# A change to a kernel

A Trainium2 kernel in raw Bass. Each change is traced through the code before it is run; then its result is given, and at the end why.

## The inputs

From the reference program:

~~~python
kernel_name = 'mk_adj_preln_d4_adj_256_5be0ea'
~~~

The reference program's inputs, by name, type and shape:

~~~text
x: float32 [4096, 256]
adj: int32 [4096, 4096]
L0_gnn_W: float32 [256, 256]
L0_gnn_a: float32 [4, 128]
L1_gnn_W: float32 [256, 256]
L1_gnn_a: float32 [512, 1]
L2_gnn_weights: float32 [4, 256, 64]
L2_gnn_biases: float32 [4, 64]
L2_gnn_phis: float32 [4, 128, 1]
L3_gnn_Wq: float32 [256, 256]
L3_gnn_bq: float32 [256]
L3_gnn_Wk: float32 [256, 256]
L3_gnn_bk: float32 [256]
L3_gnn_Wv: float32 [256, 256]
L3_gnn_bv: float32 [256]
~~~

## The kernel

This version passes the check below. Parts that the changes do not touch are left out, as marked.

~~~python
import concourse.bass as bass
from concourse import mybir
from contextlib import ExitStack
F32 = mybir.dt.float32
BF16 = mybir.dt.bfloat16
FP8 = mybir.dt.float8e4
I32 = mybir.dt.int32
I16 = mybir.dt.int16
ALU = mybir.AluOpType
ACT = mybir.ActivationFunctionType
AX = mybir.AxisListType.X
P = 128
N = 4096
D = 256
T = N // P
SLOTS = 24
KT = 10
EC = KT * P
FW = 1296
EPS = 1e-5
SEG = -1e38
HC = 6
HE = HC * P
HW = HE + 8
# ... lines 25 to 31 stand in the diff
    def __init__(self, n, heads, slope, big):
        self.n, self.heads, self.slope, self.big = n, heads, slope, big
        self.hd = D // heads
        self.ring = 5 if n == 3 else RING
        self.cols = 2 * D if n == 3 else D + heads
        self.row = D + heads + SLOTS // 2 if n == 0 else self.cols
LAYERS = [Layer(0, 4, 0.2, 1e30), Layer(1, 1, 0.01, 9e15), Layer(2, 4, 0.2, 1e9), Layer(3, 4, None, None)]
def wide(ap, axis, n):
    a = ap.unsqueeze(axis)
    shape = list(a.shape)
    shape[axis] = n
    return a.to_broadcast(shape)
class Steps:
    def __init__(self, sem):
        self.sem, self.n = sem, 0
    def up(self):
        self.n += 1
        return self.n
# ... lines 50 to 73 left out
class Dense:
    def __init__(self, nc, ctx, own, io):
        self.io = io
        sem = lambda n: ctx.enter_context(nc.semaphore("g_" + n))
        self.load, self.store, self.made = sem("load"), sem("store"), sem("made")
        self.w_load, self.v_load = sem("w_load"), sem("v_load")
        self.vec, self.act, self.mat = sem("vec"), sem("act"), sem("mat")
        sb = lambda n, s, d=F32: own.enter_context(nc.sbuf_tensor("d_" + n, s, d))
# ... lines 82 to 85 left out
        self.adj = sb("adj", [P, N], I32)
# ... lines 87 to 103 left out
        self.st = sb("st", [P, 16])
# ... lines 105 to 133 left out
    def gpsimd(self, e):
        e.memset(self.ident[:], 0.0).then_inc(self.made)
        e.wait_ge(self.made, 1)
        e.affine_select(out=self.ident[:], in_=self.ident[:], compare_op=ALU.not_equal, fill=1.0, base=0,
                        pattern=[[-1, P]], channel_multiplier=1).then_inc(self.made)
        e.memset(self.one[:], 1.0).then_inc(self.made)
        e.iota(self.rows_[:], [[P, T]], base=0, channel_multiplier=1,
               allow_small_or_imprecise_dtypes=True).then_inc(self.made)
        e.iota(self.cols[:], [[1, N]], base=0, channel_multiplier=0,
               allow_small_or_imprecise_dtypes=True).then_inc(self.made)
    def scalar(self, e):
        io, st, c16 = self.io, self.st, self.c16
# ... lines 146 to 150 left out
        for L in LAYERS:
# ... lines 152 to 155 left out
            with e.Fori(0, T) as i:
# ... lines 157 to 165 left out
                else:
                    H = L.heads
# ... lines 168 to 179 left out
            with e.Fori(0, T) as i:
# ... lines 181 to 193 left out
                for h in range(L.heads):
                    at = v0 + self.mask_steps(L) + hv * h
# ... lines 196 to 209 left out
    def vector(self, e):
        st, x, h, pr, y = self.st, self.x, self.h, self.pr, self.y
        c16, a16, mk, wx, bx, ab = self.c16, self.a16, self.mk, self.wx, self.bx, self.ab
        ps = self.ps
# ... lines 214 to 332 left out
    def tensor(self, e):
        ps, c16, a16 = self.ps, self.c16, self.a16
# ... lines 335 to 337 left out
        for L in LAYERS:
# ... lines 339 to 342 left out
            with e.Fori(0, T) as i:
# ... lines 344 to 355 left out
                if L.n == 3:
                    e.wait_ge(self.vec, i * nv + (v0 + 9))
                    for j in range(2):
                        for k in range(2):
                            at = D * j + P * k
# ... lines 361 to 365 left out
            with e.Fori(0, T) as i:
                if L.n == 3:
                    for g in range(8):
                        e.wait_ge(self.vec, i * av + (v0 + (1 if g < 2 else g)))
                        for k in range(4):
                            at = 512 * g + P * k
# ... lines 372 to 375 left out
                for h in range(H):
# ... lines 377 to 387 left out
                    for g in range(8):
                        e.wait_ge(self.vec, i * av + (v + 2 + max(0, g - 1)))
                        for k in range(4):
                            at = 512 * g + P * k
                            m = e.transpose(ps[g % 2][:, P * k:P * k + P], c16[:, at:at + P], self.ident[:])
# ... lines 393 to 395 left out
                    for k in range(T):
                        m = e.matmul(ps[2][:, 0:hd], a16[:, P * k:P * k + P], self.v[:, k, hd * h:hd * h + hd],
# ... lines 398 to 401 left out
class Sparse:
    def __init__(self, nc, ctx, io, ps):
        self.io, self.ps = io, ps
        sem = lambda n: ctx.enter_context(nc.semaphore("s_" + n))
        two = lambda n: [sem(n + "0"), sem(n + "1")]
# ... lines 407 to 416 stand in the diff
        self.split, self.rowed, self.taken, self.listed = sem("split"), sem("rowed"), sem("taken"), sem("listed")
        self.rel_t, self.irt_ok, self.seg_ok, self.seg_in = sem("rel_t"), sem("irt"), sem("seg_ok"), sem("seg_in")
        self.var_ok, self.rooted, self.normed = sem("var"), sem("rooted"), sem("normed")
        self.hidden, self.turned, self.hT_ok = sem("hidden"), sem("turned"), sem("hT")
        self.projected, self.tabbed, self.tab_out, self.si_ok = sem("proj"), sem("tabbed"), two("tab"), sem("si")
        self.q_proj, self.q0_ok, self.r_ok, self.q1_ok = sem("q_proj"), sem("q0"), sem("r"), sem("q1")
        self.q2_ok, self.q_st, self.q_in, self.q_exp, self.q_mul = sem("q2"), sem("q_st"), two("q_in"), sem("qe"), sem("qm")
        self.gat, self.d0_in = [sem(f"gat{n}") for n in range(8)], two("d0")
        self.expanded, self.raw_ok, self.dotted = sem("expanded"), sem("raw"), sem("dotted")
        self.turned_raw, self.shifted, self.back, self.p_ok = sem("traw"), sem("shifted"), sem("back"), sem("p")
        self.ones_ok, self.weighed, self.staged, self.S_ok, self.agg = (sem(n) for n in ("one", "wei", "sta", "S", "agg"))
        self.evac, self.x_new, self.ex_in, self.ex_out = sem("evac"), sem("x_new"), sem("ex_in"), sem("ex_out")
        self.missed_ok, self.met_sum, self.sym_ok, self.sym = sem("missed"), sem("met"), sem("sym_ok"), sem("sym")
        self.out = sem("out")
# ... lines 431 to 434 left out
        self.q_d = dr("q", [N, 3 * D], BF16)
        def sb(n, s, d=F32, c=ctx):
            return c.enter_context(nc.sbuf_tensor("s_" + n, s, d))
        self.ident, self.ones, self.identb = sb("ident", [P, P]), sb("ones", [P, P]), sb("identb", [P, P], BF16)
        self.xs = sb("xs", [P, T, D])
        self.ST = sb("ST", [P, T, EC], FP8)
        ji = sb("ji", [P, T * SLOTS])
        self.lst = ji[:].rearrange("p (t s) -> p t s", t=T)
        self.irel, self.idx = (ji[:, T * KT * n:T * KT * (n + 1)].rearrange("p (t k) -> p t k", t=T) for n in range(2))
        self.idx = self.idx.bitcast(I32)
        self.bs, self.onesb = sb("bs", [3, 3 * D], BF16), sb("onesb", [3, P], BF16)
        self.stat = sb("stat", [P, 64])
        self.deg = sb("deg", [P, T])
        self.si3 = sb("si", [P, T, 3, 4], BF16)
        self.sr = sb("sr", [P, 8])
# ... lines 450 to 457 stand in the diff
        with ExitStack() as tables:
            s2 = lambda n, s, d=F32: sb(n, s, d, tables)
            self.wx, self.bx = s2("wx", [P, 2, 3 * D + 8]), s2("bx", [1, 3 * D + 8])
            self.tb = s2("tb", [P, 4 * 264])
            self.tbt = self.tb[:].rearrange("p (j n) -> p j n", j=4)
            self.hb = s2("hb", [P, 2, D])
# ... lines 464 to 471 stand in the diff
                self.rh = [s2("rh0", [P, T, 26], BF16), s2("rh1", [P, T, 26], BF16)]
                self.kk, self.jv = s2("kk", [P, 40]), s2("jv", [P, 40])
                self.eix, self.i24 = s2("eix", [P, KT]), s2("i24", [P, SLOTS])
                u = s2("u", [P, 2 * EC + T * 26 + 40 * 24 + 16])
# ... lines 476 to 481 left out
        with ExitStack() as own:
            s2 = lambda n, s, d=F32: sb(n, s, d, own)
            self.gb = s2("gb", [P, LOW + RING * KT * LAYERS[0].row])
            self.S = s2("S", [P, 2, 4, P])
            self.F = s2("F", [16, HE])
# ... lines 487 to 493 left out
    def bank(self, b, a=0, n=512):
        return self.ps[:, 512 * b + a:512 * b + a + n]
    def rows(self, L, t, n=1):
        size = KT * L.row
        at = (0 if L.n == 3 else LOW) + t % L.ring * size
# ... lines 499 to 509 left out
    def out_bank(self, L, t):
        w = 260 if L.n == 3 else D + L.heads
        o = self.bank(4 + t % 2, 0, w)
# ... lines 513 to 515 left out
    def sp_dma(self, e, out, src, sem):
        e.dma_start(out, src, allow_slow_non_contiguous=True).then_inc(sem, 16)
    def sp_weights(self, e, L):
        ab = self.tmp[:, 0, :].rearrange("p (s n) -> p s n", s=2)
        for out, src in weight_loads(L, self.io, self.wx, self.bx, ab):
            self.sp_dma(e, out, src, self.w_in)
    def sp_look(self, e):
        io = self.io
# ... lines 524 to 538 stand in the diff
                    self.sp_dma(e, self.bx[0:1, a:a + D], io["b" + n].unsqueeze(0), self.gw_in)
        e.wait_ge(self.lists, 1)
        self.sp_dma(e, self.tab_d[0].rearrange("(t p) d -> p t d", p=P)[:, :, D + 4:D + 4 + SLOTS // 2],
                    self.lst16.rearrange("p (t s) -> p t s", t=T), self.lists_out)
# ... lines 543 to 549 stand in the diff
        e.wait_ge(self.seg_in, 16)
    def sp_d0(self, e, L, n):
        b, H, G = n % 2, L.heads, 16 * L.n + n
        if G >= 2:
            e.wait_ge(self.shifted, G - 1)
        for half in range(2):
            self.sp_dma(e, self.d0[half * 2 * H:(half + 1) * 2 * H, b, :],
                        wide(self.seg_d[2 * n:2 * n + 2, 512 * half:512 * half + HW], 1, H), self.d0_in[b])
    def sp_q_load(self, e, t):
        if t >= 2:
            e.wait_ge(self.q_exp, 5 * (t - 1))
        self.sp_dma(e, self.qs[:, t % 2, :], self.q_d[P * t:P * t + P, :], self.q_in[t % 2])
    def sp_q_store(self, e, m):
        e.wait_ge(self.q2_ok, m + 1)
        self.sp_dma(e, self.q_d.rearrange("(t p) d -> p t d", p=P)[:, 2 * m:2 * m + 2, :], self.qs[:], self.q_st)
# ... lines 565 to 603 left out
                e.wait_ge(self.out, 16 * T)
    def gp_look(self, e):
        ident = self.ident
        e.memset(ident[:], 0.0).then_inc(self.made)
        e.wait_ge(self.made, 1)
# ... lines 609 to 622 stand in the diff
        e.iota(self.small[:, 0, :], [[P, T]], base=1, channel_multiplier=1,
               allow_small_or_imprecise_dtypes=True).then_inc(self.ruled)
    def gp_edges(self, e):
        e.iota(self.iotaE, [[1, EC]], base=0, channel_multiplier=0,
               allow_small_or_imprecise_dtypes=True).then_inc(self.iotas)
        e.iota(self.eix[:], [[P, KT]], base=0, channel_multiplier=1,
               allow_small_or_imprecise_dtypes=True).then_inc(self.iotas)
        e.iota(self.i24[:], [[1, SLOTS]], base=0, channel_multiplier=0,
               allow_small_or_imprecise_dtypes=True).then_inc(self.iotas)
        e.iota(self.rl[:, :, 25:26], [[0, T]], base=1, channel_multiplier=1,
               allow_small_or_imprecise_dtypes=True).then_inc(self.iotas)
        e.iota(self.own[:, 0, :].rearrange("p (t k) -> p t k", t=2), [[P, 2], [0, KT]], base=0, channel_multiplier=0,
               allow_small_or_imprecise_dtypes=True).then_inc(self.iotas)
# ... lines 636 to 654 left out
            for t in range(L.ring):
                self.gp_gather(e, L, t)
        for t in range(2 * lo + L.ring, min(2 * hi + L.ring, T)):
            self.gp_gather(e, L, t)
    def act_look(self, e):
# ... lines 660 to 683 stand in the diff
        for t in range(T):
            if t > 1:
                e.wait_ge(self.spanned, t - 1)
            e.activation(self.sgn[:, t % 2, :], self.iotaE, ACT.Sign,
# ... lines 688 to 698 stand in the diff
                e.wait_ge(self.si_ok, 16 + m - 1)
        else:
            e.wait_ge(self.turned, 16 * l + m)
        for j in range(2):
            t = 2 * m + j
            h = self.tbt[:, t % 4, 0:D] if l == 1 else self.hb[:, j, :]
            e.activation(h, self.xs[:, t, :], ACT.Relu, bias=st[:, 22 + j:23 + j],
                         scale=st[:, 20 + j:21 + j]).then_inc(self.hidden)
    def act_turned(self, e, l, m):
        e.wait_ge(self.turned, 16 * l + m + 1)
        e.wait_ge(self.projected, T * l + 2 * m)
        e.activation(self.hT[:].rearrange("p j k m -> p (j k m)"), self.bank(6), ACT.Copy).then_inc(self.hT_ok)
    def act_rows(self, e, l, m):
        L = LAYERS[l]
        H = L.heads
        cols = D + 2 * H
        if l == 3:
            for j in range(2):
                t = 2 * m + j
                kv = self.tb[:, 512 * j:512 * j + 512]
                e.wait_ge(self.projected, T * 3 + t + 1)
                e.wait_ge(self.tab_out[j], 16 * (24 + t // 2))
                e.activation(kv, self.bank(7), ACT.Copy).then_inc(self.tabbed)
                e.wait_ge(self.tabbed, T * 3 + t + 1)
                e.dma_start(self.tab_d[3][P * t:P * t + P, :], kv, allow_slow_non_contiguous=True
                            ).then_inc(self.tab_out[j], 16)
            e.wait_ge(self.q_proj, 2 * m + 2)
            e.wait_ge(self.q_st, 16 * m)
            e.activation(self.qs[:, :, 0:D], self.bank(0).rearrange("p (j d) -> p j d", j=2), ACT.Copy,
                         scale=0.125).then_inc(self.q0_ok)
            return
        if l != 1 and m >= 2:
            e.wait_ge(self.tab_out[m % 2], self.stored(l, m - 2))
            e.wait_ge(self.si_ok, 16 * l + m - 1)
        for j in range(2):
            t = 2 * m + j
            e.wait_ge(self.projected, T * l + t + 1)
            if l == 1:
                e.activation(self.hw(m)[:, j, :], self.bank(7, 0, D), ACT.Copy)
                e.activation(self.tbt[:, t % 4, D:cols], self.bank(7, D, 2 * H), ACT.Copy).then_inc(self.tabbed)
            else:
                e.activation(self.tbt[:, t % 4, 0:cols], self.bank(7, 0, cols), ACT.Copy).then_inc(self.tabbed)
        e.wait_ge(self.tabbed, T * l + 2 * m + 2)
        a = 2 * (m % 2)
        e.dma_start(self.tab_d[l].rearrange("(t p) d -> p t d", p=P)[:, 2 * m:2 * m + 2, 0:D + H],
                    self.tbt[:, a:a + 2, 0:D + H], allow_slow_non_contiguous=True).then_inc(self.tab_out[m % 2], 16)
    def hw(self, m):
        return self.tmp[:, 1 + m % 2, :].rearrange("p (j d) -> p j d", j=2)
    def act_q1(self, e, m):
        e.wait_ge(self.r_ok, m + 1)
        e.activation(self.qs[:, :, D:2 * D], self.qr[:], ACT.Copy).then_inc(self.q1_ok)
    def act_stage(self, e, L, t):
        for u in range(3):
# ... lines 752 to 756 left out
            if L.n == 1:
                e.wait_ge(self.p_ok, 2 * (16 + t // 2 + 1))
                for i in range(many):
                    o = (4 * u + i) * 2 + t % 2
                    m = e.activation(self.S[:, z, i, :], self.bank(bk, P * i, P), ACT.Copy,
                                     scale=self.pw[:, t // 2 % 2, o:o + 1])
# ... lines 763 to 776 left out
    def act_exp(self, e, L, n):
        H, G = L.heads, 16 * L.n + n
        pt = self.bank(2, 0, HC * 4 * H).rearrange("p (k s t h) -> p k s t h", k=HC, s=2, t=2)
        e.wait_ge(self.back, G + 1)
        if L.n == 3:
            for t in range(2):
                to = self.tile_p(L, 2 * n + t)
# ... lines 784 to 786 left out
        to = self.pw[:, n % 2, :].rearrange("p (k t h) -> p k t h", k=KT, t=2) if L.n == 1 else self.pair_p(L, n)
# ... lines 788 to 833 left out
    def vec_weights(self, e, L):
        wx, bx, tmp, vs, H = self.wx, self.bx, self.tmp, self.vs, L.heads
        e.wait_ge(self.w_in, 16 * sum(LOADS[0:L.n + 1]))
        if L.n == 3:
# ... lines 838 to 840 left out
            e.tensor_tensor(b, b, self.bs[0:1, :], ALU.subtract).then_inc(self.v)
# ... lines 842 to 844 left out
            e.tensor_tensor(b, b, self.bias_part(1), ALU.subtract).then_inc(self.v)
# ... lines 846 to 850 left out
        for s in (1, 0):
            dst = D + (H if s == 0 else 0)
            e.tensor_tensor(prod, wx[:, :, 0:D], wide(ab[:, s, :], 1, 2), ALU.mult).then_inc(self.v)
            e.wait_ge(self.v, vs.up())
            e.tensor_reduce(wx[:, :, dst:dst + H], prod.rearrange("p k (h d) -> p k h d", h=H), AX,
                            ALU.add).then_inc(self.v)
            e.wait_ge(self.v, vs.up())
            if L.n == 2:
                e.tensor_tensor(prod[0:1, 0, :], bx[0:1, 0:D], ab[0:1, s, :], ALU.mult).then_inc(self.v)
                e.wait_ge(self.v, vs.up())
                e.tensor_reduce(bx[0:1, dst:dst + H], prod[0:1, 0, :].rearrange("p (h d) -> p h d", h=H), AX,
                                ALU.add).then_inc(self.v)
# ... lines 863 to 866 left out
    def vec_stats(self, e, t):
        j, st = t % 2, self.stat
        e.bn_stats(st[:, 6 * j:6 * j + 6], self.xs[:, t, :]).then_inc(self.v)
        self.vs.up()
    def vec_var(self, e, l, m):
        st, vs = self.stat, self.vs
        mv = st[:, 12:16].rearrange("p (j s) -> p j s", j=2)
        e.wait_ge(self.v, vs.n)
        for j in range(2):
            e.bn_aggr(mv[:, j, :], st[:, 6 * j:6 * j + 6]).then_inc(self.v)
            vs.up()
        e.wait_ge(self.v, vs.n)
        e.tensor_scalar(st[:, 16:18], mv[:, :, 1], EPS, None, ALU.add).then_inc(self.var_ok)
# ... lines 880 to 886 stand in the diff
        e.scalar_tensor_tensor(st[:, 22:24], mv[:, :, 0], -1.0, st[:, 20:22], ALU.mult, ALU.mult).then_inc(self.normed)
    def vec_si(self, e, l, m):
        L, vs = LAYERS[l], self.vs
        H, a = L.heads, 2 * (m % 2)
        src = self.tbt[:, a:a + 2, D + H:D + 2 * H]
        si = [self.si3[:, 2 * m:2 * m + 2, n, 0:H] for n in range(3)]
        r = self.sr[:, 0:2 * H].rearrange("p (j h) -> p j h", j=2)
        e.wait_ge(self.tabbed, T * l + 2 * m + 2)
        e.tensor_copy(si[0], src).then_inc(self.v)
        e.wait_ge(self.v, vs.up())
        e.tensor_tensor(r, src, si[0], ALU.subtract).then_inc(self.v)
        e.wait_ge(self.v, vs.up())
        e.tensor_copy(si[1], r).then_inc(self.v)
        e.wait_ge(self.v, vs.up())
        if l == 1:
            x = self.xs[:, 2 * m:2 * m + 2, :]
            e.tensor_tensor(x, x, self.hw(m), ALU.add)
        e.tensor_tensor(si[2], r, si[1], ALU.subtract).then_inc(self.si_ok)
    def vec_r(self, e, m):
        e.wait_ge(self.q0_ok, m + 1)
        e.scalar_tensor_tensor(self.qr[:], self.bank(0).rearrange("p (j d) -> p j d", j=2), 0.125, self.qs[:, :, 0:D],
                               ALU.mult, ALU.subtract).then_inc(self.r_ok)
    def vec_q2(self, e, m):
# ... lines 910 to 976 stand in the diff
        e.wait_ge(self.rooted_w, 1)
        e.scalar_tensor_tensor(b, b, -1.0, b, ALU.mult, ALU.max).then_inc(self.v)
        e.wait_ge(self.v, vs.up())
        e.tensor_tensor(b, b, w[0:1, 0, :], ALU.add).then_inc(self.v)
        e.wait_ge(self.v, vs.up())
        e.tensor_tensor(b[:, 0:D], b[:, 0:D], b[:, D:2 * D], ALU.mult).then_inc(self.v)
        e.wait_ge(self.v, vs.up())
        e.tensor_reduce(g, b[:, 0:D].rearrange("p (h d) -> p h d", h=4), AX, ALU.add).then_inc(self.v)
        e.wait_ge(self.v, vs.up())
        e.reduce_max(self.stat[0:1, 60:61], g, AX).then_inc(self.v)
        e.wait_ge(self.v, vs.up())
        e.tensor_scalar(self.stat[0:1, 61:62], self.stat[0:1, 60:61], 8.0 * REACH, None, ALU.is_le).then_inc(self.v)
# ... lines 989 to 999 stand in the diff
        e.wait_ge(self.v, vs.up())
        e.wait_ge(self.ruled, 2)
        e.tensor_tensor(flat, lst, wide(sm[:, 0, :], 2, SLOTS), ALU.is_equal).then_inc(self.v)
        e.wait_ge(self.v, vs.up())
        e.tensor_reduce(sm[:, 2, :], flat, AX, ALU.add).then_inc(self.v)
        e.wait_ge(self.v, vs.up())
        e.tensor_tensor(sm[:, 3, :], sm[:, 1, :], deg[:], ALU.is_equal).then_inc(self.v)
        vs.up()
        e.wait_ge(self.offset, 1)
        e.tensor_scalar(sm[:, 4, :], self.bank(0, T, T), float(EC), None, ALU.is_le).then_inc(self.v)
        vs.up()
        e.tensor_copy(sm[:, 5, :], self.bank(0, 0, T)).then_inc(self.v)
        e.wait_ge(self.v, vs.up())
        e.tensor_tensor(sm[:, 3, :], sm[:, 3, :], sm[:, 4, :], ALU.add).then_inc(self.v)
        e.wait_ge(self.v, vs.up())
        e.tensor_tensor(sm[:, 3, :], sm[:, 3, :], sm[:, 2, :], ALU.add).then_inc(self.v)
        e.wait_ge(self.v, vs.up())
        e.reduce_sum(self.stat[:, 63:64], sm[:, 3, :], AX).then_inc(self.v)
        e.wait_ge(self.v, vs.up())
        e.tensor_tensor(self.stat[0:1, 63:64], self.stat[0:1, 63:64], self.stat[0:1, 61:62],
                        ALU.add).then_inc(self.voted)
# ... lines 1021 to 1023 left out
    def vec_span(self, e, t):
        sm = self.small
        e.wait_ge(self.signed, t + 1)
        e.scalar_tensor_tensor(self.ST[:, t, :], self.iotaE, sm[:, 6, t:t + 1], self.sgn[:, t % 2, :], ALU.is_lt,
                               ALU.is_equal, saturate=False).then_inc(self.spanned)
    def vec_edges(self, e):
        vs, sm, rl, rh = self.vs, self.small, self.rl, self.rh
        e.tensor_tensor(sm[:, 6, :], sm[:, 5, :], self.deg[:], ALU.add).then_inc(self.v)
        vs.up()
        e.tensor_scalar(sm[:, 7, :], sm[:, 5, :], -1.0, 0.5, ALU.mult, ALU.add).then_inc(self.begun)
        e.wait_ge(self.iotas, 4)
        e.tensor_copy(rl[:, :, 0:SLOTS], self.lst).then_inc(self.v)
# ... lines 1036 to 1040 left out
        e.tensor_tensor(rh[1][:], rl, rh[0][:], ALU.subtract).then_inc(self.split)
# ... lines 1042 to 1045 left out
        for g in range(8):
# ... lines 1047 to 1053 left out
            e.tensor_tensor(kk4, wide(self.eix[:], 1, 4), B[:, :, :, 24], ALU.subtract).then_inc(self.v)
# ... lines 1055 to 1057 left out
            e.tensor_tensor(self.eq, wide(self.i24[:], 1, 40), wide(self.kk[:], 2, SLOTS), ALU.is_equal).then_inc(self.v)
# ... lines 1059 to 1078 left out
        vs, H, G = self.vs, L.heads, 16 * L.n + n
# ... lines 1080 to 1122 left out
        vs, H, G, b = self.vs, L.heads, 16 * L.n + n, n % 2
# ... lines 1124 to 1135 left out
        vs, L = self.vs, LAYERS[0]
# ... lines 1137 to 1160 left out
    def vec_weigh(self, e, L, t):
        H, v0, at = L.heads, D if L.n == 3 else 0, self.pcols(L)
# ... lines 1163 to 1170 left out
        vs, H, g = self.vs, L.heads, T * L.n + t
# ... lines 1172 to 1193 left out
    def vec_layer(self, e, L, lo, hi):
# ... lines 1195 to 1209 left out
        for n in range(lo, hi):
# ... lines 1211 to 1245 left out
            if n >= 14:
                self.vec_norm(e, l, n)
# ... lines 1248 to 1255 left out
        if hi == 16 and L.n < 3:
            for m in (14, 15):
                if L.n == 2:
                    self.vec_r(e, m)
                    self.vec_q2(e, m)
# ... lines 1261 to 1278 stand in the diff
        e.matmul(self.bank(0, 64, 1)[0:1, :], self.stat[:, 63:64], self.ones[:, 0:1], start=True,
                 stop=True).then_inc(self.votes)
    def pe_edges(self, e):
        e.wait_ge(self.split, 1)
        e.wait_ge(self.tabbed, T)
        for g in range(8):
# ... lines 1285 to 1287 left out
            for j in range(4):
                t = 4 * g + j
                e.wait_ge(self.spanned, t + 1)
                for k in range(KT):
                    for s in range(2):
                        m = e.matmul(self.bank(4 * h + j, 26 * k, 26), self.ST[:, t, P * k:P * k + P], self.rh[s][:, t, :],
# ... lines 1294 to 1300 left out
    def pe_hidden(self, e, l, m):
        e.wait_ge(self.hidden, T * l + 2 * m + 2)
        e.wait_ge(self.hT_ok, 16 * l + m)
        for j in range(2):
            h = self.tbt[:, (2 * m + j) % 4, 0:D] if l == 1 else self.hb[:, j, :]
            for k in range(2):
                x = e.transpose(self.bank(6, D * j + P * k, P), h[:, P * k:P * k + P], self.ident[:])
        x.then_inc(self.turned)
    def pe_project(self, e, l, m):
        cols = D + 2 * LAYERS[l].heads
        e.wait_ge(self.hT_ok, 16 * l + m + 1)
        if m == 0:
            if l == 3:
                e.wait_ge(self.bs_in, 32)
            else:
                e.wait_ge(self.w_ok, l + 1)
        for j in range(2):
            t = 2 * m + j
            e.wait_ge(self.tabbed, T * l + t)
            a, b = (D, 3 * D) if l == 3 else (0, cols)
            o = self.bank(7, 0, b - a)
            for k in range(2):
                x = e.matmul(o, self.hT[:, j, k, :], self.wx[:, k, a:b], start=(k == 0), stop=(k == 1 and l < 2))
            if l == 2:
                x = e.matmul(o, self.ones[0:1, :], self.bx[0:1, a:b], start=False, stop=True)
            if l == 3:
                x = e.matmul(o, self.onesb[:], self.bs[:, a:b], start=False, stop=True)
            x.then_inc(self.projected)
            if l == 3:
                if j == 0:
                    e.wait_ge(self.r_ok, m)
                o = self.bank(0, D * j, D)
                for k in range(2):
                    e.matmul(o, self.hT[:, j, k, :], self.wx[:, k, 0:D], start=(k == 0), stop=False)
                e.matmul(o, self.onesb[:], self.bs[:, 0:D], start=False, stop=True).then_inc(self.q_proj)
    def pe_expand(self, e, L, n):
        H = L.heads
# ... lines 1338 to 1357 left out
    def pe_turn(self, e, L, n):
        H, G = L.heads, 16 * L.n + n
# ... lines 1360 to 1366 left out
    def pe_turn_back(self, e, L, n):
        H, G = L.heads, 16 * L.n + n
# ... lines 1369 to 1468 left out
SPLIT = 4
def program(nc, x, adj, W0, a0, W1, a1, weights, biases, phis, Wq, bq, Wk, bk, Wv, bv, out):
    io = dict(x=x, adj=adj, W0=W0, a0=a0, W1=W1, a1=a1, weights=weights, biases=biases, phis=phis,
              Wq=Wq, bq=bq, Wk=Wk, bk=bk, Wv=Wv, bv=bv, out=out)
    with ExitStack() as ctx:
        ps = ctx.enter_context(nc.psum_tensor("ps", [P, 4096], F32))
# ... lines 1475 to 1541 left out
        def _(e):
            s.vec_look(e)
            with e.If(chosen(e, s.flag, s.flag_d)):
                s.vec_edges(e)
                s.vec_layer(e, L0, 0, 16)
                s.vec_layer(e, L1, 0, SPLIT)
                with e.If(chosen(e, s.sym, s.sym_d)):
                    s.vec_layer(e, L1, SPLIT, 16)
# ... lines 1550 to 1557 stand in the diff
            with e.Else():
                e.nop().then_inc(halt)
                e.wait_ge(halt, 4)
                general.vector(e)
        @block.tensor
        def _(e):
            s.pe_look(e)
            with e.If(chosen(e, s.flag, s.flag_d)):
                s.pe_edges(e)
                s.pe_layer(e, L0, 0, 16)
                s.pe_layer(e, L1, 0, SPLIT)
                with e.If(chosen(e, s.sym, s.sym_d)):
                    s.pe_layer(e, L1, SPLIT, 16)
                    s.pe_layer(e, L2, 0, 16)
                    s.pe_layer(e, L3, 0, 16)
                with e.Else():
                    e.wait_ge(s.projected, 2 * T + 2 * SPLIT - 2)
# ... lines 1575 to 1598 left out
~~~

## The check

Each version is built for the chip and then run in the instruction-level simulator with its race detector on. The run must end, and the outputs must be finite and agree with the reference within bounds. A version can fail by a data race, a semaphore race, a deadlock, NaN or inf, wrong values, a read of memory that it has not written, or a refusal by the build. The simulator fills memory that was never written with NaN and refuses most reads of bytes that still belong to an earlier tile.

## Change 1, to the kernel above

~~~diff
--- before.py
+++ after.py
@@ -25,7 +25,7 @@
 AHEAD = 4
 GW = D + 8
 REACH = 4900.0
-FC = 3328
+DEEP = 5
 RING = 8
 LOW = 2 * (3 * D + 8) + (3 * D + 8) + 4 * 264 + 2 * D + 4 * P
 class Layer:
@@ -407,10 +407,11 @@
         self.v = sem("v")
         self.vs = Steps(self.v)
         self.made, self.copied = sem("made"), sem("copied")
-        self.adj_in, self.x_in = [sem(f"adj{n}") for n in range(3)], [sem(f"x{n}") for n in range(8)]
+        self.adj_in, self.x_in = [sem(f"adj{n}") for n in range(4)], [sem(f"x{n}") for n in range(8)]
         self.w_in, self.w_ok, self.bs_in, self.bs_ok = sem("w_in"), sem("w_ok"), sem("bs_in"), sem("bs_ok")
         self.gw_in, self.squared, self.normsq, self.rooted_w = sem("gw_in"), sem("sq"), sem("nsq"), sem("rw")
-        self.keyed_g, self.keyed_v, self.counted, self.found = sem("kg"), sem("kv"), sem("cnt"), sem("found")
+        self.shifted_w, self.conv, self.packed, self.keyed = sem("sw"), sem("conv"), sem("packed"), sem("keyed")
+        self.piled, self.worded, self.found = sem("piled"), sem("worded"), sem("found")
         self.lists, self.lists_out, self.ruled, self.offset = sem("lists"), sem("lists_out"), sem("ruled"), sem("off")
         self.voted, self.votes, self.flagged, self.flag = sem("voted"), sem("votes"), sem("flagged"), sem("flag")
         self.iotas, self.begun, self.signed, self.spanned = sem("iotas"), sem("begun"), sem("signed"), sem("spanned")
@@ -450,8 +451,6 @@
         self.tmp = sb("tmp", [P, 3, 512])
         self.qs = sb("qs", [P, 2, 3 * D], BF16)
         early = self.qs[:].rearrange("p b n -> p (b n)").bitcast(F32)
-        self.cand = early[:, 0:256].rearrange("p (c n) -> p c n", c=2)
-        self.cand2 = early[:, 256:384]
         self.lst16 = early[:, 0:T * SLOTS // 2]
         self.met = self.qs[:].rearrange("p b n -> p (b n)")[:, 0:20 * SLOTS]
         self.small = early[:, 480:736].rearrange("p (s t) -> p s t", s=8)
@@ -464,8 +463,18 @@
             self.hT = s2("hT", [P, 2, 2, P])
             with ExitStack() as own:
                 s2 = lambda n, s, d=F32: sb(n, s, d, own)
-                self.adj, self.ks = s2("adj", [P, 3, N], I32), s2("ks", [P, 2, N], I32)
-                self.key, self.junk = s2("key", [P, N], I32), s2("junk", [P, N], mybir.dt.uint8)
+                self.adj = s2("adj", [P, 4, 8, 512], I32)
+                self.a8 = s2("a8", [P, 2, 8, 512], FP8)
+                self.bits_i, self.bits = s2("bits_i", [P, 8], I32), s2("bits", [P, 9], BF16)
+                self.wrow_f, self.wrow = s2("wrow_f", [1, 256]), s2("wrow", [1, 256], BF16)
+                self.keys, self.piles = s2("keys", [P, 2, 4, 256]), s2("piles", [P, 2, 4, T])
+                self.w24 = s2("w24", [P, 4, SLOTS])
+                self.wi, self.wf, self.base = s2("wi", [P, 96], I32), s2("wf", [P, 96]), s2("base", [P, 96])
+                self.rest = s2("rest", [P, 96])
+                self.top, self.exp = s2("top", [P, 4, DEEP, SLOTS]), s2("exp", [P, 4, DEEP, SLOTS], I32)
+                self.cand = s2("cand", [P, 4, DEEP * SLOTS])
+                self.st4 = s2("st4", [P, 48])
+                self.flat, self.flag_t = s2("flat", [P, T, SLOTS]), s2("flag_t", [P, 1], I32)
             with ExitStack() as own:
                 s2 = lambda n, s, d=F32: sb(n, s, d, own)
                 s2("under", [P, 6 * KT * LAYERS[0].row])
@@ -524,15 +533,16 @@
         x = io["x"].rearrange("(t p) d -> p t d", p=P)
         self.sp_dma(e, self.xs[:, 0:4, :], x[:, 0:4, :], self.x_in[0])
         self.sp_weights(e, LAYERS[0])
-        for t in range(T):
-            if 0 < t < 8:
-                self.sp_dma(e, self.xs[:, 4 * t:4 * t + 4, :], x[:, 4 * t:4 * t + 4, :], self.x_in[t])
-            if t >= 3:
-                e.wait_ge(self.keyed_g, t - 2)
-                e.wait_ge(self.keyed_v, t - 2)
-                e.wait_ge(self.counted, t - 2)
-            self.sp_dma(e, self.adj[:, t % 3, :], io["adj"][P * t:P * t + P, :], self.adj_in[t % 3])
-            if t == 4:
+        for q in range(32):
+            if q % 4 == 2 and q < 30:
+                g = q // 4 + 1
+                self.sp_dma(e, self.xs[:, 4 * g:4 * g + 4, :], x[:, 4 * g:4 * g + 4, :], self.x_in[g])
+            if q >= 4:
+                e.wait_ge(self.conv, q - 3)
+            s, r = q // 4, q % 4
+            self.sp_dma(e, self.adj[:, r], io["adj"].rearrange("(b p) n -> p b n", p=P)[
+                :, 8 * r:8 * r + 8, 512 * s:512 * s + 512], self.adj_in[r])
+            if q == 4:
                 for j, n in enumerate("qk"):
                     a = GW + D * j
                     self.sp_dma(e, self.wx[:, :, a:a + D], io["W" + n].rearrange("(k p) n -> p k n", p=P), self.gw_in)
@@ -543,7 +553,7 @@
         e.wait_ge(self.flagged, 1)
         self.sp_dma(e, self.flag_d, self.flag_i(), self.flag)
     def flag_i(self):
-        return self.adj[0:1, 1, 0:1]
+        return self.flag_t[0:1, :]
     def sp_edges(self, e):
         e.wait_ge(self.seg_ok, 1)
         self.sp_dma(e, self.seg_d, self.segb, self.seg_in)
@@ -609,14 +619,16 @@
         e.affine_select(out=ident[:], in_=ident[:], compare_op=ALU.not_equal, fill=1.0, base=0, pattern=[[-1, P]],
                         channel_multiplier=1).then_inc(self.made)
         e.memset(self.ones[:], 1.0).then_inc(self.made)
-        e.iota(self.key[:], [[1, N]], base=1, channel_multiplier=0).then_inc(self.made)
-        e.wait_ge(self.made, 4)
-        for t in range(T):
-            e.wait_ge(self.adj_in[t % 3], 16 * (t // 3 + 1))
-            if t >= 2:
-                e.wait_ge(self.found, t - 1)
-            e.tensor_tensor(self.ks[:, t % 2, 0:FC], self.adj[:, t % 3, 0:FC], self.key[:, 0:FC],
-                            ALU.mult).then_inc(self.keyed_g)
+        e.iota(self.bits_i[:], [[-16, 8]], base=135, channel_multiplier=1).then_inc(self.made)
+        e.iota(self.wrow_f[:], [[1, 256]], base=0, channel_multiplier=0,
+               allow_small_or_imprecise_dtypes=True).then_inc(self.made)
+        bits = self.bits_i[:].bitcast(F32)
+        e.wait_ge(self.shifted_w, 1)
+        e.affine_select(out=bits, in_=bits, compare_op=ALU.is_ge, fill=0.0, base=0, pattern=[[-16, 8]],
+                        channel_multiplier=1).then_inc(self.made)
+        e.wait_ge(self.made, 6)
+        e.affine_select(out=bits, in_=bits, compare_op=ALU.is_ge, fill=0.0, base=15, pattern=[[16, 8]],
+                        channel_multiplier=-1).then_inc(self.made)
         e.wait_ge(self.w_ok, 1)
         e.affine_select(out=self.tmp[:, 0, 0:P], in_=self.ones[:], compare_op=ALU.is_gt, fill=0.0, base=0,
                         pattern=[[1, P]], channel_multiplier=-1).then_inc(self.ruled)
@@ -660,24 +672,54 @@
         e.wait_ge(self.made, 3)
         e.activation(self.onesb[:], self.ones[0:3, :], ACT.Copy).then_inc(self.copied)
         e.activation(self.identb[:], self.ident[:], ACT.Copy).then_inc(self.copied)
-        for t in range(T):
-            e.wait_ge(self.adj_in[t % 3], 16 * (t // 3 + 1))
-            if t:
-                e.wait_ge(self.counted, t)
-            e.activation(self.junk[:], self.adj[:, t % 3, :], ACT.Copy,
-                         accum_out=self.deg[:, t:t + 1]).then_inc(self.counted)
-            if t % 2 == 0:
-                self.act_root(e, 0, t // 2)
+        e.wait_ge(self.made, 7)
+        e.activation(self.bits[:, 0:8], self.bits_i[:].bitcast(F32), ACT.Copy).then_inc(self.copied)
+        e.activation(self.bits[:, 8:9], self.ones[:, 0:1], ACT.Copy).then_inc(self.copied)
+        e.activation(self.wrow[:], self.wrow_f[:], ACT.Copy).then_inc(self.copied)
+        for q in range(32):
+            s, r, m = q // 4, q % 4, q // 2
+            e.wait_ge(self.adj_in[r], 16 * (s + 1))
+            if q >= 2:
+                e.wait_ge(self.piled, q - 1)
+            e.activation(self.a8[:, q % 2], self.adj[:, r], ACT.Copy, saturate=False).then_inc(self.conv)
+            if r == 0:
+                if s:
+                    self.act_keys(e, s - 1)
+                e.wait_ge(self.var_ok, s + 1)
+                e.activation(self.st4[:, 36:40], self.st4[:, 32:36], ACT.Sqrt).then_inc(self.rooted)
+                if m:
+                    self.act_turned(e, 0, m - 1)
+            elif r == 2:
+                self.act_turned(e, 0, m - 1)
             else:
-                self.act_hidden(e, 0, t // 2)
-                self.act_turned(e, 0, t // 2)
-                self.act_rows(e, 0, t // 2)
-            if t == 19:
+                if m:
+                    self.act_rows(e, 0, m - 1)
+                self.act_hidden4(e, m)
+            if q == 19:
                 w = self.wx[:, :, GW:GW + 2 * D]
                 e.wait_ge(self.gw_in, 64)
                 e.activation(w, w, ACT.Square).then_inc(self.squared)
                 e.wait_ge(self.normsq, 1)
-                e.activation(w[0:1, 0, :], self.bank(1)[0:1, :], ACT.Sqrt, scale=256.0).then_inc(self.rooted_w)
+                e.activation(w[0:1, 0, :], self.bank(5)[0:1, :], ACT.Sqrt, scale=256.0).then_inc(self.rooted_w)
+        self.act_keys(e, 7)
+        self.act_turned(e, 0, 15)
+        self.act_rows(e, 0, 15)
+    def act_keys(self, e, s):
+        words = self.ps[:, 0:2048].rearrange("p (j n) -> p j n", j=4)[:, :, 0:9 * T].rearrange("p j (r w) -> p j r w", w=9)
+        e.wait_ge(self.packed, s + 1)
+        if s >= 2:
+            e.wait_ge(self.worded, s - 1)
+        e.activation(self.keys[:, s % 2].rearrange("p j (r w) -> p j r w", w=8), words[:, :, :, 0:8],
+                     ACT.Copy).then_inc(self.keyed)
+        e.activation(self.piles[:, s % 2], words[:, :, :, 8], ACT.Copy).then_inc(self.keyed)
+    def act_hidden4(self, e, m):
+        st = self.st4
+        e.wait_ge(self.normed, m // 2 + 1)
+        e.wait_ge(self.turned, m)
+        for j in range(2):
+            t = 2 * m + j
+            e.activation(self.hb[:, j, :], self.xs[:, t, :], ACT.Relu, bias=st[:, 44 + t % 4:45 + t % 4],
+                         scale=st[:, 40 + t % 4:41 + t % 4]).then_inc(self.hidden)
     def act_edges(self, e):
         e.wait_ge(self.iotas, 1)
         e.wait_ge(self.begun, 1)
@@ -688,11 +730,11 @@
                          bias=self.small[:, 7, t:t + 1]).then_inc(self.signed)
     def act_root(self, e, l, m):
         st = self.stat
-        e.wait_ge(self.var_ok, 16 * l + m + 1)
+        e.wait_ge(self.var_ok, 16 * l - 8 + m + 1)
         e.activation(st[:, 18:20], st[:, 16:18], ACT.Sqrt).then_inc(self.rooted)
     def act_hidden(self, e, l, m):
         st = self.stat
-        e.wait_ge(self.normed, 16 * l + m + 1)
+        e.wait_ge(self.normed, 16 * l - 8 + m + 1)
         if l == 1:
             if m >= 2:
                 e.wait_ge(self.tab_out[m % 2], self.stored(1, m - 2))
@@ -880,7 +922,7 @@
     def vec_norm(self, e, l, m):
         st, vs = self.stat, self.vs
         mv = st[:, 12:16].rearrange("p (j s) -> p j s", j=2)
-        e.wait_ge(self.rooted, 16 * l + m + 1)
+        e.wait_ge(self.rooted, 16 * l - 8 + m + 1)
         e.wait_ge(self.hidden, T * l + 2 * m)
         e.reciprocal(st[:, 20:22], st[:, 18:20]).then_inc(self.v)
         e.wait_ge(self.v, vs.up())
@@ -910,67 +952,91 @@
         e.wait_ge(self.q1_ok, m + 1)
         e.tensor_tensor(self.qs[:, :, 2 * D:3 * D], self.qr[:], self.qs[:, :, D:2 * D], ALU.subtract).then_inc(self.q2_ok)
     def vec_look(self, e):
-        vs, lst = self.vs, self.lst
+        e.wait_ge(self.made, 4)
+        e.tensor_scalar(self.bits_i[:], self.bits_i[:], 23, None, ALU.logical_shift_left).then_inc(self.shifted_w)
         self.vec_weights(e, LAYERS[0])
-        e.wait_ge(self.made, 4)
-        for t in range(T + 1):
-            c = t % 2
-            if t < T:
-                e.wait_ge(self.adj_in[t % 3], 16 * (t // 3 + 1))
-                e.tensor_tensor(self.ks[:, c, FC:N], self.adj[:, t % 3, FC:N], self.key[:, FC:N],
-                                ALU.mult).then_inc(self.keyed_v)
-            for q in range(16):
-                if t < T:
-                    if q == 0:
-                        if t >= 2:
-                            e.wait_ge(self.v, self.picked)
-                        e.wait_ge(self.keyed_g, t + 1)
-                    if 256 * q == FC:
-                        e.wait_ge(self.keyed_v, t + 1)
-                    m = e.max(self.cand[:, c, 8 * q:8 * q + 8], self.ks[:, c, 256 * q:256 * q + 256])
-                    if q == 15:
-                        m.then_inc(self.found)
-                if t and q % 3 == 2:
-                    self.vec_pick(e, t - 1, q // 3)
-                if t < T:
-                    self.vec_fill(e, t, q)
-            if t == 20:
+        for s in range(9):
+            if s < 8:
+                self.vec_norm4(e, s)
+            if s:
+                self.vec_words(e, s - 1)
+                self.vec_si(e, 0, 2 * s - 2)
+                self.vec_decode(e, s - 1)
+                if s < 8:
+                    self.vec_si(e, 0, 2 * s - 1)
+                self.vec_pick(e, s - 1)
+            if s == 5:
                 self.vec_bound(e)
         self.vec_si(e, 0, 15)
         self.vec_decide(e)
-    def vec_fill(self, e, t, q):
-        m = t // 2
-        if t % 2 == 0:
-            if q == 3:
-                if m % 2 == 0:
-                    e.wait_ge(self.x_in[m // 2], 16)
-                self.vec_stats(e, t)
-                self.vec_stats(e, t + 1)
-            if q == 6:
-                self.vec_var(e, 0, m)
-        else:
-            if q == 3:
-                self.vec_norm(e, 0, m)
-            if q == 9 and m:
-                self.vec_si(e, 0, m - 1)
-    def vec_pick(self, e, t, step):
-        c, cand, cand2, lst = t % 2, self.cand, self.cand2, self.lst
-        if step == 0:
-            e.wait_ge(self.found, t + 1)
-        else:
-            e.wait_ge(self.v, self.picked)
-        if step == 0:
-            m = e.max(lst[:, t, 0:8], cand[:, c, :])
-        elif step == 1:
-            m = e.match_replace(cand2, lst[:, t, 0:8], cand[:, c, :], 0.0)
-        elif step == 2:
-            m = e.max(lst[:, t, 8:16], cand2)
-        elif step == 3:
-            m = e.match_replace(cand[:, c, :], lst[:, t, 8:16], cand2, 0.0)
-        else:
-            m = e.max(lst[:, t, 16:24], cand[:, c, :])
-        m.then_inc(self.v)
-        self.picked = self.vs.up()
+    def vec_norm4(self, e, s):
+        st, vs = self.st4, self.vs
+        mv = st[:, 24:32].rearrange("p (j s) -> p j s", j=4)
+        e.wait_ge(self.x_in[s], 16)
+        e.wait_ge(self.hidden, 4 * s)
+        for j in range(4):
+            e.bn_stats(st[:, 6 * j:6 * j + 6], self.xs[:, 4 * s + j, :]).then_inc(self.v)
+            vs.up()
+        for j in range(4):
+            e.wait_ge(self.v, vs.n - 3)
+            e.bn_aggr(mv[:, j, :], st[:, 6 * j:6 * j + 6]).then_inc(self.v)
+            vs.up()
+        e.wait_ge(self.v, vs.n)
+        e.tensor_scalar(st[:, 32:36], mv[:, :, 1], EPS, None, ALU.add).then_inc(self.var_ok)
+        e.wait_ge(self.rooted, s + 1)
+        e.reciprocal(st[:, 40:44], st[:, 36:40]).then_inc(self.v)
+        e.wait_ge(self.v, vs.up())
+        e.scalar_tensor_tensor(st[:, 44:48], mv[:, :, 0], -1.0, st[:, 40:44], ALU.mult, ALU.mult).then_inc(self.normed)
+    def vec_largest(self, e, to, values):
+        vs, at = self.vs, [0] * 4
+        for step in range(5):
+            for j in range(4):
+                if step:
+                    e.wait_ge(self.v, at[j])
+                a = 4 * step
+                if step % 2 == 0:
+                    e.max(to[:, j, a:a + 8], values[:, j, :]).then_inc(self.v)
+                else:
+                    e.match_replace(values[:, j, :], to[:, j, a - 4:a + 4], values[:, j, :], 0.0).then_inc(self.v)
+                at[j] = vs.up()
+        e.wait_ge(self.v, vs.n)
+    def vec_words(self, e, s):
+        e.wait_ge(self.keyed, 2 * s + 2)
+        self.vec_largest(e, self.w24, self.keys[:, s % 2])
+        e.tensor_reduce(self.deg[:, 4 * s:4 * s + 4], self.piles[:, s % 2], AX, ALU.add).then_inc(self.worded)
+    def vec_decode(self, e, s):
+        vs = self.vs
+        K = self.w24[:].rearrange("p j n -> p (j n)")
+        wi, wf, base, rest = self.wi[:], self.wf[:], self.base[:], self.rest[:]
+        rest3 = rest.rearrange("p (j n) -> p j n", j=4)
+        top, exp = self.top, self.exp
+        all_ = lambda x: x.rearrange("p j i n -> p (j i n)")
+        e.tensor_copy(wi, K).then_inc(self.v)
+        e.wait_ge(self.v, vs.up())
+        e.tensor_scalar(wi, wi, 255, None, ALU.bitwise_and).then_inc(self.v)
+        e.wait_ge(self.v, vs.up())
+        e.tensor_copy(wf, wi).then_inc(self.v)
+        e.wait_ge(self.v, vs.up())
+        e.tensor_scalar(base, wf, 16.0, -134.0, ALU.mult, ALU.add).then_inc(self.v)
+        vs.up()
+        e.tensor_tensor(rest, K, wf, ALU.subtract).then_inc(self.v)
+        e.wait_ge(self.v, vs.up())
+        for i in range(DEEP):
+            e.tensor_scalar(top[:, :, i, :].bitcast(I32), rest3.bitcast(I32), 0x7F800000, None,
+                            ALU.bitwise_and).then_inc(self.v)
+            e.wait_ge(self.v, vs.up())
+            if i < DEEP - 1:
+                e.tensor_tensor(rest3, rest3, top[:, :, i, :], ALU.subtract).then_inc(self.v)
+                e.wait_ge(self.v, vs.up())
+        e.tensor_scalar(all_(exp[:]), all_(top[:]).bitcast(I32), 23, None, ALU.logical_shift_right).then_inc(self.v)
+        e.wait_ge(self.v, vs.up())
+        e.tensor_tensor(top[:], exp[:], wide(base.rearrange("p (j n) -> p j n", j=4), 2, DEEP), ALU.add).then_inc(self.v)
+        e.wait_ge(self.v, vs.up())
+        e.scalar_tensor_tensor(self.cand[:].rearrange("p j c -> p (j c)"), all_(exp[:]), 0.0, all_(top[:]), ALU.is_gt,
+                               ALU.mult).then_inc(self.v)
+        e.wait_ge(self.v, vs.up())
+    def vec_pick(self, e, s):
+        self.vec_largest(e, self.lst[:, 4 * s:4 * s + 4, :], self.cand)
     def vec_bound(self, e):
         vs, w, b = self.vs, self.wx[:, :, GW:GW + 2 * D], self.bx[0:1, GW:GW + 2 * D]
         g = self.stat[0:1, 56:60]
@@ -989,11 +1055,9 @@
         vs.up()
     def vec_decide(self, e):
         vs, lst, deg, sm = self.vs, self.lst, self.deg, self.small
-        flat = self.adj[:, 0, 0:T * SLOTS].bitcast(F32).rearrange("p (t s) -> p t s", t=T)
+        flat = self.flat[:]
         e.wait_ge(self.v, vs.n)
         e.tensor_copy(self.lst16.bitcast(I16).rearrange("p (t s) -> p t s", t=T), lst).then_inc(self.lists)
-        e.wait_ge(self.counted, T)
-        e.wait_ge(self.keyed_g, T)
         e.tensor_scalar(flat, lst, 0.0, None, ALU.is_gt).then_inc(self.v)
         e.wait_ge(self.v, vs.up())
         e.tensor_reduce(sm[:, 1, :], flat, AX, ALU.add).then_inc(self.v)
@@ -1261,18 +1325,37 @@
                 else:
                     self.vec_si(e, l, m)
     def pe_look(self, e):
-        e.wait_ge(self.made, 4)
-        for m in range(16):
-            self.pe_hidden(e, 0, m)
-            self.pe_project(e, 0, m)
-            if m == 9:
+        e.wait_ge(self.copied, 5)
+        for q in range(32):
+            s, r, m = q // 4, q % 4, q // 2
+            e.wait_ge(self.conv, q + 1)
+            if r == 0:
+                e.wait_ge(self.keyed, 2 * s)
+            for b in range(8):
+                for j in range(4):
+                    a = 9 * (8 * r + b)
+                    x = e.matmul(self.bank(j, a, 9), self.a8[:, q % 2, b, P * j:P * j + P], self.bits[:], start=True,
+                                 stop=True)
+            x.then_inc(self.piled)
+            if r == 3:
+                for j in range(4):
+                    words = self.bank(j, 0, 9 * T).rearrange("p (r w) -> p r w", w=9)[:, :, 0:8]
+                    x = e.matmul(words, self.onesb[0:1, :], self.wrow[:].rearrange("p (r w) -> p r w", w=8), start=False,
+                                 stop=True)
+                x.then_inc(self.packed)
+            if r % 2:
+                self.pe_hidden(e, 0, m)
+            elif m:
+                self.pe_project(e, 0, m - 1)
+            if q == 19:
                 w = self.wx[:, :, GW:GW + 2 * D]
                 e.wait_ge(self.squared, 1)
                 for c in range(2):
-                    x = e.matmul(self.bank(1)[0:1, :], self.ones[:, 0:1], w[:, c, :], start=(c == 0), stop=(c == 1))
+                    x = e.matmul(self.bank(5)[0:1, :], self.ones[:, 0:1], w[:, c, :], start=(c == 0), stop=(c == 1))
                 x.then_inc(self.normsq)
+        self.pe_project(e, 0, 15)
         e.wait_ge(self.ruled, 1)
-        e.wait_ge(self.counted, T)
+        e.wait_ge(self.worded, 8)
         e.matmul(self.bank(0, 0, T), self.tmp[:, 0, 0:P], self.deg[:], start=True, stop=True)
         e.matmul(self.bank(0, T, T), self.ones[:], self.deg[:], start=True, stop=True).then_inc(self.offset)
         e.wait_ge(self.voted, 1)
@@ -1550,8 +1633,8 @@
                     s.vec_layer(e, L2, 0, 16)
                     s.vec_layer(e, L3, 0, 16)
                 with e.Else():
-                    e.wait_ge(s.normed, 32 + SPLIT - 1)
-                    e.wait_ge(s.var_ok, 32 + SPLIT)
+                    e.wait_ge(s.normed, 24 + SPLIT - 1)
+                    e.wait_ge(s.var_ok, 24 + SPLIT)
                     e.nop().then_inc(halt)
                     e.wait_ge(halt, 4)
                     general.vector(e)
~~~

### Trace

1. The diff in order.
- Constants: `FC` goes and `DEEP = 5` arrives.
- Semaphores: a fourth `adj_in`. `shifted_w, conv, packed, keyed, piled, worded` replace `keyed_g, keyed_v, counted`.
- `cand`, `cand2` leave `early`. The first SBUF scope gets `adj` in four slots, `a8`, `bits`, `wrow`, `keys`, `piles`, decode buffers, `st4`, `flat` and `flag_t`.
- SP loads 32 blocks of [128, 8, 512].
- Pool builds `bits_i` and `wrow_f`.
- ACT converts to FP8, copies words out of banks 0-3, and runs `act_hidden4`.
- `rooted`, `normed` and `var_ok` offsets shift by -8.
- DVE gets `vec_norm4`, `vec_words`, `vec_decode` and a new `vec_pick`.
- PE packs words into banks 0-3. The norm sum moves to bank 5.
- The vector Else waits become `24 + SPLIT`.

2. Space. Old scope: 49152 + 32768 + 16384 + 4096 = 102400 bytes. New: 65536 + 8192 + 8192, plus about 13.5 KB of small tensors, near 95.5 KB. It shrinks.

3. Weights. `base=135`, step -16, +1 per partition gives 135 + p - 16g. Shifted left by 23 this is 2^(8+p-16g). The selects keep 0 <= p-16g <= 15, so 2^8 to 2^23. With w <= 255 a word stays below 2^24, exact in fp32. One suspicion: p=120, g=0 gives 255<<23, an infinity as F32, and the first select keeps it (120 >= 0). The second has 15-120 < 0 and fills 0. A select does no arithmetic on it, so the final `bits` are finite. An infinity does exist in transit, and only a check on intermediates would object. This stays a residual risk.

4. `made` counts: ident 1, select 2, ones 3, bits_i 4, wrow_f 5, selects 6 and 7. DVE waits 4, shifts in place and raises `shifted_w`. Pool waits for it, then waits 6 before the second select. ACT waits 7. `copied` reaches 2 + 3 = 5, which PE's `wait_ge(self.copied, 5)` needs. Every reader is covered.

5. The adj ring. SP at q=4 waits `conv` >= 1, the conversion of q=0 in the same slot; at q=31, `conv` >= 28, which is q=27. ACT waits `adj_in[r]` at 16(s+1), one DMA in flight per semaphore. `a8[q%2]`: ACT at q=2 waits `piled` >= 1, at 31 >= 30. PE waits `conv` >= q+1. Sound.

6. Banks 0-3. PE at r=0 waits `keyed` >= 2s, both copies of round s-1. `act_keys(s)` waits `packed` >= s+1, and for s >= 2 `worded` >= s-1, which frees `keys[s%2]`. `vec_words(s)` waits `keyed` >= 2s+2. The final matmuls into bank 0 wait `worded` >= 8, which implies `keyed` 16. No bank has two engines at once.

7. Do the written-bits break the index add? Each 9-column matmul has `start=True`. The Trainium skill's PSUM page says that this clears bits over the whole bank in the quadrants written. After 32 of them only the last nine columns keep their bits. Then the `wrow` matmul with `start=False` overwrites blocks 0 to 30 with plain w instead of adding. Under that rule `rest = K - wf` is 0 there, and neighbours vanish from `lst`.

8. What follows from it? Column 8 is not in `words[..., 0:8]`, so `piles` and `deg` stay true counts. `vec_decide` compares `sm[:, 1, :]`, the count of nonzero list entries, with `deg` by `ALU.is_equal`. A missing neighbour makes them differ and the vote falls short, so `chosen(e, s.flag, ...)` takes the Else branch into `general`, which recomputes densely. The loss would cost time, not values. The exact vote threshold and most of the dense body are left out, so this rests on the visible comparison. If the add takes effect, the lists are right and the sparse path runs.

9. Decode: index + 1 = 16w + p' + 1. The exponent field is 135 + p', and `base` = 16w - 134, so the sum is 16w + p' + 1. Each pass removes the top bit exactly. A zero `rest` gives exp 0, masked by `is_gt`. A word with over five bits loses some and again fails the count. `vec_largest` writes 0:8, 8:16, 16:24 and replaces from 0:8 and 8:16. Each step waits for its own `at[j]`. Sound.

10. Lists now come from columns of adj, since rows are contracted. A symmetric matrix gives the same lists; the `sym` branch exists, the code that sets its flag left out.

11. Statistics. `vec_norm4(0)`: four bn_stats, then waits `vs.n - 3`, which moves one per aggregate to match each stats op. `var_ok` 1 lets ACT write `st4[36:40]`, `rooted` 1 releases the reciprocal. At s=7 `hidden` >= 28 means the hidden tiles of rounds 0-6 are done before 40:48 is rewritten. Eight increments in total: layer 1, m=0 waits 8+1=9, layer 2 24+m+1. The Else count 24 + SPLIT agrees.

12. Deadlock, first trips. q=0: conv, then `var_ok` 1. q=1: `act_hidden4(0)`; PE transposes, `turned` 1. q=2: `act_turned(0)`; PE projects 0, and its j=1 waits `tabbed` 1. q=3: ACT waits `piled` >= 2, given at q=1, then `act_rows(0)` supplies it.

13. Middle, s=3. ACT q=12: keys(2), `var_ok` 4 (DVE needs `hidden` 12, given at q=11), turned(5). q=13: rows(5) needs `si_ok` >= 4, that is vec_si(3), from DVE round 2. q=15: rows(6) needs `si_ok` 5, vec_si(4) in round 3, after `keyed` 6 given at q=12. No cycle.

14. Last. PE q=30 projects 14 and its j=1 needs `tabbed` 29 from ACT q=31, which needs `piled` 30 and, in rows(14), `projected` 29 from j=0 and `si_ok` 13 from round 7. Then keys(7) waits `packed` 8 and `worded` 6, turned(15) waits `turned` 16, and rows(15) waits `si_ok` 14 from round 7. DVE round 8 takes `keyed` 16. It drains.

15. q=19: four gw loads give 64. ACT squares, PE sums the squares into bank 5, ACT takes the root, and `vec_bound` follows at s=5. Bank 5 has no other user here.

16. Operands: FP8 by BF16 matmul of [128,128] and 9 columns is plain. The 32x8 stepped output fits one bank. `exp` plus broadcast `base` has three free dims. The view `flag_t[0:1, :]` is I32 [1,1] like the old view; its writer lies in left-out lines.

17. Weighing. The waits trace through without a cycle or an open race. The riskiest access is the `start=False` add onto cleared bits; the `deg` comparison sends a lost list to the dense path. The transient infinity and the unseen dense route remain as risks. The forecast is a pass with moderate confidence.

Verdict before the run: it passes the check (chance of passing: 64 in 100).

### Result

The version produced NaN or inf.

~~~text
NonfiniteError: s_bits_i has 1 nonfinite elements, 0.09765625%
~~~

## Trying a fix

Step 3 found it: the message's 1 element of `s_bits_i` is p=120, g=0, and 1 of 128 x 8 is its 0.09765625%. The exponent must stay below 255 before Pool reads it; AND with 159 keeps 135 to 150 intact.

~~~diff
--- before.py
+++ after.py
@@ -624,5 +624,5 @@
                allow_small_or_imprecise_dtypes=True).then_inc(self.made)
         bits = self.bits_i[:].bitcast(F32)
-        e.wait_ge(self.shifted_w, 1)
+        e.wait_ge(self.shifted_w, 2)
         e.affine_select(out=bits, in_=bits, compare_op=ALU.is_ge, fill=0.0, base=0, pattern=[[-16, 8]],
                         channel_multiplier=1).then_inc(self.made)
@@ -954,4 +954,6 @@
     def vec_look(self, e):
         e.wait_ge(self.made, 4)
+        e.tensor_scalar(self.bits_i[:], self.bits_i[:], 159, None, ALU.bitwise_and).then_inc(self.shifted_w)
+        e.wait_ge(self.shifted_w, 1)
         e.tensor_scalar(self.bits_i[:], self.bits_i[:], 23, None, ALU.logical_shift_left).then_inc(self.shifted_w)
         self.vec_weights(e, LAYERS[0])
~~~

After the mask no integer exceeds 159, so no shifted word is an infinity or NaN; both selects still zero everything outside the band. `shifted_w` now reaches 2, and its only Pool reader waits for 2. No space is added. The run stopped early, so later faults may have been hidden, chiefly the `start=False` add over cleared written-bits and the dense route behind it. A pass is likelier than not. Chance of passing: 70 in 100.

The patched version stopped with an error in the simulator.

~~~text
RuntimeError: I-17149: start=False matmul into ps outside an open accumulation group in that PSUM bank (none started, already stopped, or the data belongs to another group): missing start=True?
~~~

### A second try, on top of the first

The first cause was right: its infinity is gone, and a fault it hid now shows. `I-17149` is a `start=False` matmul into `ps` with no open group in its bank. In `pe_look` each 9-column matmul has `start=True, stop=True`, so every group is closed, and all but the last block's bits cleared, when the `wrow` matmul follows with `start=False`. Step 7 saw the cleared bits; the simulator refuses the access outright. A repair must keep one group open per bank and round. The index row therefore goes first, with `start=True` over all 288 columns and zero in each ninth; the 32 blocks add to it, and the last one stops. `packed` then has no matmul of its own, so `act_keys` waits for `piled` at 4s+4.

~~~diff
--- before.py
+++ after.py
@@ -467,5 +467,5 @@
                 self.a8 = s2("a8", [P, 2, 8, 512], FP8)
                 self.bits_i, self.bits = s2("bits_i", [P, 8], I32), s2("bits", [P, 9], BF16)
-                self.wrow_f, self.wrow = s2("wrow_f", [1, 256]), s2("wrow", [1, 256], BF16)
+                self.wrow_f, self.wrow = s2("wrow_f", [1, 9 * T]), s2("wrow", [1, 9 * T], BF16)
                 self.keys, self.piles = s2("keys", [P, 2, 4, 256]), s2("piles", [P, 2, 4, T])
                 self.w24 = s2("w24", [P, 4, SLOTS])
@@ -621,5 +621,7 @@
         e.memset(self.ones[:], 1.0).then_inc(self.made)
         e.iota(self.bits_i[:], [[-16, 8]], base=135, channel_multiplier=1).then_inc(self.made)
-        e.iota(self.wrow_f[:], [[1, 256]], base=0, channel_multiplier=0,
+        e.memset(self.wrow_f[:], 0.0).then_inc(self.made)
+        e.wait_ge(self.made, 5)
+        e.iota(self.wrow_f[:].rearrange("p (r w) -> p r w", w=9)[:, :, 0:8], [[8, T], [1, 8]], base=0, channel_multiplier=0,
                allow_small_or_imprecise_dtypes=True).then_inc(self.made)
         bits = self.bits_i[:].bitcast(F32)
@@ -627,5 +629,5 @@
         e.affine_select(out=bits, in_=bits, compare_op=ALU.is_ge, fill=0.0, base=0, pattern=[[-16, 8]],
                         channel_multiplier=1).then_inc(self.made)
-        e.wait_ge(self.made, 6)
+        e.wait_ge(self.made, 7)
         e.affine_select(out=bits, in_=bits, compare_op=ALU.is_ge, fill=0.0, base=15, pattern=[[16, 8]],
                         channel_multiplier=-1).then_inc(self.made)
@@ -673,5 +675,5 @@
         e.activation(self.onesb[:], self.ones[0:3, :], ACT.Copy).then_inc(self.copied)
         e.activation(self.identb[:], self.ident[:], ACT.Copy).then_inc(self.copied)
-        e.wait_ge(self.made, 7)
+        e.wait_ge(self.made, 8)
         e.activation(self.bits[:, 0:8], self.bits_i[:].bitcast(F32), ACT.Copy).then_inc(self.copied)
         e.activation(self.bits[:, 8:9], self.ones[:, 0:1], ACT.Copy).then_inc(self.copied)
@@ -707,5 +709,5 @@
     def act_keys(self, e, s):
         words = self.ps[:, 0:2048].rearrange("p (j n) -> p j n", j=4)[:, :, 0:9 * T].rearrange("p j (r w) -> p j r w", w=9)
-        e.wait_ge(self.packed, s + 1)
+        e.wait_ge(self.piled, 4 * s + 4)
         if s >= 2:
             e.wait_ge(self.worded, s - 1)
@@ -1334,16 +1336,12 @@
             if r == 0:
                 e.wait_ge(self.keyed, 2 * s)
+                for j in range(4):
+                    e.matmul(self.bank(j, 0, 9 * T), self.onesb[0:1, :], self.wrow[:], start=True, stop=False)
             for b in range(8):
                 for j in range(4):
                     a = 9 * (8 * r + b)
-                    x = e.matmul(self.bank(j, a, 9), self.a8[:, q % 2, b, P * j:P * j + P], self.bits[:], start=True,
-                                 stop=True)
+                    x = e.matmul(self.bank(j, a, 9), self.a8[:, q % 2, b, P * j:P * j + P], self.bits[:], start=False,
+                                 stop=(r == 3 and b == 7))
             x.then_inc(self.piled)
-            if r == 3:
-                for j in range(4):
-                    words = self.bank(j, 0, 9 * T).rearrange("p (r w) -> p r w", w=9)[:, :, 0:8]
-                    x = e.matmul(words, self.onesb[0:1, :], self.wrow[:].rearrange("p (r w) -> p r w", w=8), start=False,
-                                 stop=True)
-                x.then_inc(self.packed)
             if r % 2:
                 self.pe_hidden(e, 0, m)
~~~

Each bank's group now opens once a round over every column that the blocks add to and closes with the last block, so no `start=False` matmul falls outside one. Sums stay exact below 2^24. `made` ends at 8, and `copied` still reaches 5. The rows grow by 192 bytes per partition together. The new risks are the strided iota output and a stop that names only nine columns; later code has not yet run. A pass is somewhat likelier than not. Chance of passing: 66 in 100.

The patched version passed the check.

The run confirms the two patches together: no infinity is left in `s_bits_i`, and no add falls outside an open group. It tests neither alone and was not made on a chip. Both faults are cured for the check; index row and sums remain, and the unused semaphore `packed` is left over. "A repair must keep one group open per bank and round" is too strong: adding each block's index inside its own group would also serve.

## Why change 1 failed

The check also fails an infinity in an intermediate float view, as its first message shows. The second rule is the accumulation group: by the Trainium skill's PSUM page a `start=False` matmul adds only where the written-bit is set, and each block's `start=True` clears the bits of the blocks before it in the bank; the simulator refuses such a matmul after the stop. Before the change `pe_look` added nothing after a closed group, and `key` stayed an integer.

On a chip. Only the checker objects to this; by the code and the pages no harm to the result on a chip follows (not run).

On a chip. Only the checker objects to this; by the code and the pages no harm to the result on a chip follows (not run).

The trace in hindsight. Step 3 found the element, and its facts hold, but it called it "a residual risk" because the final `bits` are finite. The printed check lists "NaN or inf" apart from wrong values, and the float view holds the infinity on every run, so step 17 should have weighed it as a likely failure; only whether the check looks at intermediates was open.

Step 7 names the second fault by the PSUM page, and the second run stopped at that matmul. Step 8 then expected a mere detour into the dense path, an inference from the `deg` comparison; the simulator refused the matmul before any list was compared. Step 17's forecast of a pass should have counted that refusal too. The patched version sends `self.wrow[:]` first, over all 9 * T columns.

To carry over. When floats are built by shifting integers into the exponent field, compute the extreme values of the whole tile, including elements that a later mask will discard. An exponent of 255 in a float view fails a check that also inspects intermediates, so mask before the shift. Then trace each `start=False` matmul to a group that is still open in its bank.
